# A change to a kernel

A Trainium2 kernel in Tile for eight cores. Each change is traced through the code before it is run; then its result is given, and at the end why.

## The inputs

From the reference program:

~~~python
kernel_name = 'mk_xattn_ffn_d1_seqx_r8_5b2e82'
~~~

The reference program's inputs, by name, type and shape, before any split over the cores:

~~~text
x: bfloat16 [16, 128, 128]
ctx_1024: bfloat16 [16, 128, 128]
L0_xattn_Wq: bfloat16 [128, 128]
L0_xattn_bq: bfloat16 [128]
L0_xattn_Wk: bfloat16 [128, 128]
L0_xattn_bk: bfloat16 [128]
L0_xattn_Wv: bfloat16 [128, 128]
L0_xattn_bv: bfloat16 [128]
L0_xattn_Wo: bfloat16 [128, 128]
L0_xattn_bo: bfloat16 [128]
L0_ffn_w1: bfloat16 [4, 128, 512]
L0_ffn_b1: bfloat16 [4, 512]
L0_ffn_w2: bfloat16 [4, 512, 128]
L0_ffn_b2: bfloat16 [4, 128]
L0_ffn_wr: bfloat16 [128, 4]
L0_ffn_br: bfloat16 [4]
~~~

## The kernel

This version passes the check below.

~~~python
import numpy as np
import concourse.bass as bass
import concourse.tile as tile
from concourse import mybir
from concourse.libnrt import PhysicalAddress, get_dma_mask_from_physical, logical_to_physical_core_id
BF = mybir.dt.bfloat16
F32 = mybir.dt.float32
ALU = mybir.AluOpType
ACT = mybir.ActivationFunctionType
AX = mybir.AxisListType
ET = mybir.EngineType
R8 = float(1.0 / np.sqrt(8.0))
EPS = 1e-5
def _bf16_terms(x, n):
    r = []
    for _ in range(n):
        b = np.float32(np.sqrt(max(x, 0.0)))
        b = (b.view(np.uint32) & np.uint32(0xFFFF0000)).view(np.float32)
        r.append(float(b))
        x -= float(b) ** 2
    return r
EPS3 = _bf16_terms(128 * EPS, 3)
def input_shard_spec():
    sh = (("core_a", "core_b", "hbm"), None, None)
    return {"x": sh, "ctx_1024": sh}
def _bc(ap, axis, n):
    a = ap.unsqueeze(axis)
    shape = list(a.shape)
    shape[axis] = n
    return a.broadcast_to(shape)
def kernel(tc, ins, outs):
    nc = tc.nc
    out = outs[0]
    g = lambda n: ins[n]
    with (
        tc.sbuf_pool(name="sb", bufs=1) as sb,
        tc.psum_pool(name="ps", bufs=2) as ps,
    ):
        with tc.manual_schedule(engines={ET.Activation, ET.DVE, ET.PE, ET.SP, ET.Pool}):
            o_sb = body(tc, nc, g, sb, ps)
        got = nc.dram_tensor("gathered", [8, 2, 128, 128], BF, kind="Internal")
        mark = nc.dram_tensor("mark", [1, 1], BF, kind="Internal")
        halves = [got[:, b, :, :] for b in range(2)]
        res = out[:, :, :].rearrange("(r b) s d -> b r s d", b=2)
        with tc.collective(replica_groups=[list(range(8))], shared_outs=halves, sems=2) as cc:
            for arm in tc.SwitchCoreId([ET.Pool, ET.SP]):
                rank = arm.logical % 8
                root = [logical_to_physical_core_id(arm.logical - rank + r, arm.node_id_4, trn_type="TRN2") for r in range(8)]
                to = PhysicalAddress.from_phys(root[0], node_id=arm.node_id_4)
                mask = get_dma_mask_from_physical(int(arm) % 128, root[0])
                for b in range(2):
                    cc.remote_dma(got[rank, b, :, :], o_sb[b][:], remote_sem=cc.sems[b], pid=to.pnc, routing_id=to.rid, dma_engine_mask=mask)
                if rank == 0:
                    nc.sync.dma_start(out=mark[:, :], in_=o_sb[1][0:1, 0:1])
                    for b in range(2):
                        total = sum(get_dma_mask_from_physical(p, root[0]).bit_count() for p in root)
                        cc.wait_inc(cc.sems[b], total, acquire=[halves[b]])
                        nc.sync.dma_start(out=res[b], in_=halves[b])
def body(tc, nc, g, sb, ps):
    V, S, PE, GP = nc.vector, nc.scalar, nc.tensor, nc.gpsimd
    def T(shape, name, dt=BF):
        return sb.tile(shape, dt, name=name)
    def P(tag, name, dt=F32):
        return ps.tile([128, 512 if dt == F32 else 1024], dt, name=name, tag=tag)
    def mm(o, l, r, start=False, stop=True):
        PE.matmul(o, l, r, start=start, stop=stop, skip_group_check=True)
    x_sb, c_sb = T([128, 2, 128], "x_sb"), T([128, 2, 128], "c_sb")
    wq, wk, wv, wo = (T([128, 128], n) for n in ("wq", "wk", "wv", "wo"))
    w1, w2 = T([128, 4, 512], "w1"), T([128, 4, 4, 128], "w2")
    w1r, w1c = T([128, 4, 512], "w1r"), T([128, 4, 512], "w1c")
    wr, wrr, wrd = T([128, 4], "wr"), T([128, 4], "wrr"), T([128, 4], "wrd", F32)
    wrh, wrl = T([128, 4], "wrh"), T([128, 4], "wrl")
    bqk, boc = T([128, 2], "bqk"), T([128, 1], "boc")
    bor, xb = T([128, 128], "bor"), T([128, 2, 128], "xb", F32)
    epr, bob = T([128, 4], "epr"), T([128, 128], "bob")
    b1T = T([128, 4, 4], "b1T")
    b2p, bvp = T([128, 128], "b2p"), T([128, 128], "bvp")
    D = nc.sync.dma_start
    D(out=wq[:], in_=g("L0_xattn_Wq")[:, :])
    S.dma_start(out=c_sb[:], in_=g("ctx_1024")[:, :, :].rearrange("b s d -> s b d"))
    D(out=x_sb[:], in_=g("x")[:, :, :].rearrange("b s d -> s b d"))
    S.dma_start(out=wk[:], in_=g("L0_xattn_Wk")[:, :])
    D(out=bqk[:, 1:2], in_=g("L0_xattn_bk")[:].unsqueeze(1))
    D(out=bqk[:, 0:1], in_=g("L0_xattn_bq")[:].unsqueeze(1))
    S.preload_act_table_set("natural_log_exp_and_others")
    sh = T([128, 160], "sh")
    ident = sh[:, 15:143]
    blk = T([128, 16], "blk")
    msk = T([128, 16, 16], "msk")
    kte, kto = T([128, 2, 144], "kte"), T([128, 2, 144], "kto")
    row0 = T([128, 128], "row0")
    gb, gbp = T([128, 4, 4], "gb"), T([128, 16, 4], "gbp")
    nmk = T([128, 4, 4, 4], "nmk")
    one, cen = T([128, 4], "one"), T([128, 128], "cen")
    lg = T([128, 2, 8], "lg", F32)
    mhalf, eps, ve = T([128, 1], "mhalf", F32), T([128, 1], "eps", F32), T([128, 2], "ve", F32)
    zz = T([128, 128], "zz")
    xT2 = T([128, 2, 128], "xT2")
    V.memset(zz[:], 0.0)
    V.memset(sh[:], 0.0)
    V.memset(blk[:], 1.0)
    V.memset(msk[:], 0.0)
    V.memset(eps[:], EPS)
    V.memset(kte[:], 0.0)
    V.memset(kto[:], 0.0)
    V.memset(bvp[:], 0.0)
    V.memset(row0[:], 0.0)
    V.memset(row0[0:1, :], 1.0)
    V.memset(xT2[:], 1.0)
    GP.affine_select(out=sh[:], in_=sh[:], pattern=[[-1, 160]], compare_op=ALU.not_equal, fill=1.0, base=15, channel_multiplier=1)
    GP.affine_select(out=blk[:], in_=blk[:], pattern=[[-8, 16]], compare_op=ALU.is_ge, fill=0.0, base=0, channel_multiplier=1)
    GP.affine_select(out=blk[:], in_=blk[:], pattern=[[8, 16]], compare_op=ALU.is_ge, fill=0.0, base=7, channel_multiplier=-1)
    GP.affine_select(out=msk[:], in_=msk[:], pattern=[[-1, 16], [0, 16]], compare_op=ALU.is_ge, fill=-1.0e30, base=0, channel_multiplier=1)
    GP.memset(one[:], 1.0)
    GP.memset(nmk[:], 1.0)
    GP.affine_select(out=nmk[:], in_=nmk[:], pattern=[[1, 4], [0, 4], [-1, 4]], compare_op=ALU.not_equal, fill=0.0, base=0, channel_multiplier=0)
    GP.tensor_scalar(out=cen[:], in0=ident, scalar1=-1.0 / 128, scalar2=None, op0=ALU.add)
    blkq = T([128, 16], "blkq")
    GP.tensor_scalar(out=blkq[:], in0=blk[:], scalar1=bqk[:, 0:1], scalar2=R8, op0=ALU.mult, op1=ALU.mult)
    GP.memset(mhalf[:], -0.5)
    GP.memset(wrl[:], 0.0)
    GP.memset(lg[:], -1.0e30)
    GP.memset(b2p[:], 0.0)
    GP.memset(epr[:], 0.0)
    for i, e in enumerate(EPS3):
        GP.memset(epr[0:1, i:i + 1], e)
    D(out=wv[:], in_=g("L0_xattn_Wv")[:, :])
    D(out=w1[:], in_=g("L0_ffn_w1")[:, :, :].rearrange("e d h -> d e h"))
    D(out=bvp[0:1, :], in_=g("L0_xattn_bv")[:].unsqueeze(0))
    D(out=boc[:], in_=g("L0_xattn_bo")[:].unsqueeze(1))
    D(out=bor[:], in_=g("L0_xattn_bo")[:].unsqueeze(0).broadcast_to([128, 128]))
    D(out=w1r[:], in_=g("L0_ffn_w1")[:, 127, :].unsqueeze(0).broadcast_to([128, 4, 512]))
    D(out=wo[:], in_=g("L0_xattn_Wo")[:, :])
    with nc.allow_non_contiguous_dma("2048 biases"):
        D(out=b1T[:], in_=g("L0_ffn_b1")[:, :].rearrange("e (p j) -> p e j", j=4))
    D(out=w1c[127:128, :, :], in_=g("L0_ffn_b1")[:, :].unsqueeze(0))
    D(out=w2[:], in_=g("L0_ffn_w2")[:, :, :].rearrange("e (h j) d -> h e j d", j=4))
    D(out=wr[:], in_=g("L0_ffn_wr")[:, :])
    D(out=wrr[:], in_=g("L0_ffn_wr")[127, :].unsqueeze(0).broadcast_to([128, 4]))
    D(out=wrh[127:128, :], in_=g("L0_ffn_br")[:].unsqueeze(0))
    D(out=b2p[0:4, :], in_=g("L0_ffn_b2")[:, :])
    ws = T([128, 1], "ws", F32)
    wqc = T([128, 128], "wqc")
    V.tensor_reduce(out=ws[:], in_=wq[:], axis=AX.X, op=ALU.add)
    V.scalar_tensor_tensor(out=wqc[:], in0=ws[:].broadcast_to([128, 128]), scalar=-1.0 / 128, in1=wq[:], op0=ALU.mult, op1=ALU.add)
    cT, xT = T([128, 2, 128], "cT"), T([128, 2, 128], "xT")
    wkT, wvT, wqT = (T([128, 128], n) for n in ("wkT", "wvT", "wqT"))
    woT = T([128, 2, 128], "woT")
    st1 = T([128, 2, 6], "st1", F32)
    mv1 = T([128, 2, 2], "mv1", F32)
    ln1 = T([128, 2], "ln1", F32)
    std1, rst1 = T([128, 2], "std1", F32), T([128, 2], "rst1", F32)
    dmy = P("o", "dmy")
    def warm(n, t):
        for _ in range(n):
            mm(t[:, 384:512], zz[:], zz[:], start=True)
    warm(23, dmy)
    cT_p = P("tr", "cT_p", BF)
    for b in range(2):
        PE.transpose(cT_p[:, b * 128:(b + 1) * 128], c_sb[:, b, :], ident)
    V.tensor_copy(cT[:].rearrange("p b s -> p (b s)"), cT_p[:, 0:256])
    wq_p = P("tr", "wq_p", BF)
    PE.transpose(wq_p[:, 0:128], wqc[:], ident)
    S.copy(wqT[:], wq_p[:, 0:128])
    xT_p = P("o", "xT_p", BF)
    for b in range(2):
        PE.transpose(xT_p[:, b * 128:(b + 1) * 128], x_sb[:, b, :], ident)
    V.tensor_copy(xT[:].rearrange("p b s -> p (b s)"), xT_p[:, 0:256])
    wk_p = P("o", "wk_p", BF)
    PE.transpose(wk_p[:, 0:128], wk[:], ident)
    S.copy(wkT[:], wk_p[:, 0:128])
    for b in range(2):
        V.bn_stats(out=st1[:, b, :], in_=x_sb[:, b, :])
    q_p, k_p = [P("s", "q_p0"), P("s", "q_p1")], [P("h", "k_p0e"), P("h", "k_p0o"), P("o", "k_p1")]
    qT = T([128, 2, 128], "qT")
    warm(3, q_p[0])
    mm(q_p[0][:, 0:128], wqT[:], xT[:, 0, :], start=True)
    for i in range(2):
        mm(k_p[i][:, 0:128], wkT[:], cT[:, 0, :], start=True)
    mm(k_p[2][:, 0:128], wkT[:], cT[:, 1, :], start=True)
    mm(q_p[1][:, 0:128], wqT[:], xT[:, 1, :], start=True)
    V.tensor_scalar(out=kte[:, 0, 15:143], in0=k_p[0][:, 0:128], scalar1=bqk[:, 1:2], scalar2=None, op0=ALU.add)
    for b in range(2):
        V.bn_aggr(out=mv1[:, b, :], in_=st1[:, b, :])
    S.mul(qT[:, 0, :], q_p[0][:, 0:128], R8)
    S.activation(kto[:, 0, 14:142], k_p[1][:, 0:128], ACT.Identity, bias=bqk[:, 1:2])
    pr = [T([128, 16, 128], f"pr{b}") for b in range(2)]
    sc = [None, None]
    def qk_mul(b, r, u0, n):
        base = (kte, kto)[r][:, b, 2 * u0:2 * u0 + 128]
        src = bass.AP(tensor=base.tensor, offset=base.offset, ap=[base.ap[0], [2, n], [1, 128]])
        o = pr[b][:].rearrange("p (u r) s -> p r u s", r=2)[:, r, u0:u0 + n, :]
        V.tensor_tensor(out=o, in0=_bc(qT[:, b, :], 1, n), in1=src, op=ALU.mult)
    def qk_mm(b, r, u0, n):
        if sc[b] is None:
            sc[b] = P("s", f"sc{b}")
        for u in range(u0, u0 + n):
            w = 2 * u + r
            mm(sc[b][:, w * 16:w * 16 + 16], pr[b][:, w, :], blk[:], start=(w == 0), stop=False)
    dg = T([128, 2, 128], "dg")
    kb = T([128, 32], "kb")
    kbw = T([128, 2, 256], "kbw")
    v = T([128, 2, 128], "v")
    def w1_sub(eng, e):
        eng.tensor_tensor(out=w1c[0:127, e, :], in0=w1[0:127, e, :], in1=w1r[0:127, e, :], op=ALU.subtract)
    def wr_sub():
        GP.tensor_tensor(out=wrd[0:127, :], in0=wr[0:127, :], in1=wrr[0:127, :], op=ALU.subtract)
        GP.tensor_copy(wrh[0:127, :], wrd[0:127, :])
        GP.tensor_tensor(out=wrl[0:127, :], in0=wrd[0:127, :], in1=wrh[0:127, :], op=ALU.subtract)
    qk_mul(0, 0, 0, 8)
    qk_mul(0, 1, 0, 4)
    qk_mul(0, 1, 4, 4)
    kb_p, kbw_p = [None, None], [None, None]
    def kb_mm(b):
        kb_p[b] = P("tr", f"kb_p{b}")
        mm(kb_p[b][:, 0:16], kte[:, b, 15:143], blkq[:], start=True)
        S.copy(kb[:, b * 16:(b + 1) * 16], kb_p[b][:, 0:16])
    def kbw_seed(b):
        kbw_p[b] = P("h", f"kbw_p{b}")
        mm(kbw_p[b][:, 0:256], ident, msk[:].rearrange("p w c -> p (w c)"), start=True, stop=False)
    def kbw_mm(b):
        for w in range(16):
            mm(kbw_p[b][:, w * 16:(w + 1) * 16], sh[:, w:w + 128], kb[:, b * 16:(b + 1) * 16], stop=(w == 15))
    def kbw_ev(b):
        S.copy(kbw[:, b, :], kbw_p[b][:, 0:256])
    def fill(n, t):
        for _ in range(n):
            mm(t[:, 384:512], zz[:], zz[:])
    kb_mm(0)
    kbw_seed(0)
    kbw_seed(1)
    S.activation(kte[:, 1, 15:143], k_p[2][:, 0:128], ACT.Identity, bias=bqk[:, 1:2])
    S.mul(qT[:, 1, :], q_p[1][:, 0:128], R8)
    fill(4, kbw_p[1])
    kbw_mm(0)
    S.activation(ln1[:], mv1[:, :, 1], ACT.Ln, bias=eps[:])
    S.activation(std1[:], ln1[:], ACT.Exp, scale=0.5)
    V.tensor_scalar(out=dg[:, 0, :], in0=ident, scalar1=std1[:, 0:1], scalar2=None, op0=ALU.mult)
    GP.tensor_scalar(out=dg[:, 1, :], in0=ident, scalar1=std1[:, 1:2], scalar2=None, op0=ALU.mult)
    kbw_ev(0)
    qk_mul(1, 0, 0, 8)
    qk_mm(0, 0, 0, 8)
    kb_mm(1)
    fill(4, kbw_p[1])
    S.activation(kto[:, 1, 14:142], k_p[2][:, 0:128], ACT.Identity, bias=bqk[:, 1:2])
    S.activation(rst1[:], ln1[:], ACT.Exp, scale=-0.5)
    qk_mm(0, 1, 0, 4)
    wv_p = P("o", "wv_p", BF)
    PE.transpose(wv_p[:, 0:128], wv[:], ident)
    S.copy(wvT[:].rearrange("p (d h) -> p h d", d=8), wv_p[:, 0:128].rearrange("p (h d) -> p h d", d=8))
    qk_mm(0, 1, 4, 4)
    mm(sc[0][:, 0:256], dg[:, 0, :], kbw[:, 0, :], stop=False)
    kbw_mm(1)
    S.activation(bob[:], zz[:], ACT.Identity, bias=boc[:])
    kbw_ev(1)
    nm = T([128, 2, 16], "nm")
    a = [T([128, 16, 16], f"a{b}") for b in range(2)]
    ash = [T([128, 16, 16], f"ash{b}") for b in range(2)]
    def maxes(b):
        V.tensor_reduce(out=nm[:, b, :], in_=sc[b][:, 0:256].rearrange("p (w h) -> p h w", w=16), axis=AX.X, op=ALU.max, negate=True)
        mm(sc[b][:, 0:256], ident, _bc(nm[:, b, :], 1, 16))
        S.activation(a[b][:].rearrange("p w h -> p (w h)"), sc[b][:, 0:256], ACT.Exp, scale=rst1[:, b:b + 1])
    def shifts(b):
        for h in range(2):
            ap_ = P("tr", f"ash_p{b}{h}")
            for w in range(8 * h, 8 * h + 8):
                c = (w - 8 * h) * 16
                mm(ap_[:, c:c + 16], sh[:, 30 - w:158 - w], a[b][:, w, :], start=(c == 0), stop=(c == 112))
            S.copy(ash[b][:, 8 * h:8 * h + 8, :].rearrange("p w h -> p (w h)"), ap_[:, 0:128])
    sm_p = [None]
    def sums(b):
        if sm_p[0] is None:
            sm_p[0] = P("h", "sm_p")
        for w in range(16):
            mm(sm_p[0][:, b * 16:(b + 1) * 16], ident, a[b][:, w, :], start=(w == 0), stop=(w == 15))
    v_p = P("o", "v_p")
    for b in range(2):
        mm(v_p[:, b * 128:(b + 1) * 128], row0[:], bvp[:].rearrange("o (h d) -> o d h", d=8), start=(b == 0), stop=False)
    for b in range(2):
        mm(v_p[:, b * 128:(b + 1) * 128], cT[:, b, :], wvT[:])
    fill(4, v_p)
    maxes(0)
    S.copy(v[:].rearrange("p b c -> p (b c)"), v_p[:, 0:256])
    qk_mm(1, 0, 0, 8)
    qk_mul(1, 1, 0, 8)
    w1_sub(V, 3)
    qk_mm(1, 1, 0, 4)
    qk_mm(1, 1, 4, 4)
    mm(sc[1][:, 0:256], dg[:, 1, :], kbw[:, 1, :], stop=False)
    GP.tensor_tensor(out=xb[:], in0=x_sb[:], in1=_bc(bor[:], 1, 2), op=ALU.add)
    wop = T([128, 128], "wop")
    GP.tensor_copy(wop[:].rearrange("o (d h) -> o d h", d=8), wo[:].rearrange("o (h d) -> o d h", d=8))
    w1_sub(GP, 0)
    w1_sub(GP, 1)
    wr_sub()
    w1_sub(GP, 2)
    shifts(0)
    wo_p = P("o", "wo_p")
    mm(wo_p[:, 0:128], wop[:], ident, start=True)
    mm(wo_p[:, 128:256], wop[:], cen[:])
    S.copy(woT[:].rearrange("p c d -> p (c d)"), wo_p[:, 0:256])
    maxes(1)
    sums(0)
    pv = [T([128, 16, 128], f"pv{b}") for b in range(2)]
    o_p = [None, None]
    def av(b, w0, n):
        V.tensor_tensor(
            out=pv[b][:, w0:w0 + n, :].rearrange("p w (d h) -> p w d h", h=16),
            in0=_bc(v[:, b, :].rearrange("p (d h) -> p d h", h=16), 1, n),
            in1=_bc(ash[b][:, w0:w0 + n, :], 2, 8), op=ALU.mult)
    def av_mm(b, w0, n):
        if o_p[b] is None:
            o_p[b] = P("o", f"o_p{b}")
        for w in range(w0, w0 + n):
            mm(o_p[b][:, 0:128], pv[b][:, w, :], sh[:, w:w + 128], start=(w == 0), stop=(w == 15))
    r16, rc = T([128, 2, 16], "r16", F32), T([128, 2, 128], "rc")
    rT = T([128, 2, 128], "rT", F32)
    oT = T([128, 2, 128], "oT")
    x2_p, x2T_p = [None, None], [None, None]
    sq, rst2 = T([128, 131], "sq"), T([128, 2], "rst2")
    x2, x2T = T([128, 2, 128], "x2", F32), T([128, 2, 128], "x2T", F32)
    def recip(b):
        V.reciprocal(r16[:, b, :], sm_p[0][:, b * 16:(b + 1) * 16])
    def rc_bc(b):
        V.tensor_copy(rc[:, b, :].rearrange("p (d h) -> p d h", h=16), _bc(r16[:, b, :], 1, 8))
    def r_tr(b, ev):
        t = P("tr", f"rT_p{b}")
        mm(t[:, 0:128], rc[:, b, :], ident, start=True)
        ev(rT[:, b, :], t[:, 0:128])
    def norm(b):
        V.tensor_tensor(out=oT[:, b, :], in0=o_p[b][:, 0:128], in1=rT[:, b, :], op=ALU.mult)
    def x2c_seed(b):
        t = x2_p[b] = P("s", f"x2_p{b}")
        mm(t[:, 0:128], xT[:, b, :], cen[:], start=True, stop=False)
        mm(t[:, 0:128], bob[:], cen[:], stop=False)
        mm(t[:, 128:131], row0[:], epr[:, 0:3], stop=False)
    def x2T_seed(b):
        t = x2T_p[b] = P("tr", f"x2T_p{b}")
        mm(t[:, 0:128], cen[:], xT[:, b, :], start=True, stop=False)
        mm(t[:, 0:128], cen[:], bob[:], stop=False)
    def x2c_mm(b):
        mm(x2_p[b][:, 0:128], oT[:, b, :], woT[:, 1, :])
        mm(x2T_p[b][:, 0:128], woT[:, 1, :], oT[:, b, :])
    def ln2_stats(b):
        S.activation(sq[:], x2_p[b][:, 0:131], ACT.Square, scale=float(1.0 / np.sqrt(128.0)), accum_out=ve[:, b:b + 1])
        GP.tensor_tensor(out=rst2[:, b:b + 1], in0=ve[:, b:b + 1], in1=mhalf[:], op=ALU.pow)
    def x2T_ev(b):
        V.tensor_copy(x2T[:, b, :], x2T_p[b][:, 0:128])
    rb_p = [None, None]
    def x2_mm(b, tag):
        t = rb_p[b] = P(tag, f"rb_p{b}")
        mm(t[:, 128:256], oT[:, b, :], woT[:, 0, :], start=True)
    def ln2_norm(b):
        mm(rb_p[b][:, 0:128], rst2[:, b:b + 1].broadcast_to([128, 128]), ident)
        V.tensor_tensor(out=xT2[0:127, b, :], in0=rb_p[b][0:127, 0:128], in1=x2T[0:127, b, :], op=ALU.mult)
    def x2_add(b):
        V.tensor_tensor(out=x2[:, b, :], in0=rb_p[b][:, 128:256], in1=xb[:, b, :], op=ALU.add)
    RT = T([128, 4], "RT")
    top, hs = T([128, 2, 8], "top", F32), T([128, 2], "hs", F32)
    th, gt = T([128, 2, 4], "th", F32), T([128, 2, 4], "gt", F32)
    def router_mm(b):
        l_p = P("tr", f"l_p{b}")
        mm(l_p[:, 0:4], xT2[:, b, :], wrh[:], start=True, stop=False)
        mm(l_p[:, 0:4], xT2[:, b, :], wrl[:])
        return l_p
    def router(b):
        V.max(out=top[:, b, :], in_=lg[:, b, :])
        V.tensor_scalar(out=hs[:, b:b + 1], in0=top[:, b, 0:1], scalar1=top[:, b, 1:2], scalar2=-0.5, op0=ALU.add, op1=ALU.mult)
    def gates(b):
        S.activation(th[:, b, :], lg[:, b, 0:4], ACT.Tanh, bias=hs[:, b:b + 1])
        V.tensor_scalar(out=th[:, b, :], in0=th[:, b, :], scalar1=1.0, scalar2=0.5, op0=ALU.add, op1=ALU.mult)
        V.scalar_tensor_tensor(out=gt[:, b, :], in0=lg[:, b, 0:4], scalar=top[:, b, 1:2], in1=th[:, b, :], op0=ALU.is_ge, op1=ALU.mult)
    yv = {}
    hT = [[T([128, 512], f"hT{b}{e}") for e in range(4)] for b in range(2)]
    acc = T([128, 2, 128], "acc", F32)
    o_sb = [T([128, 128], f"o_sb{b}") for b in range(2)]
    w1j = w1c[:].rearrange("d e (p j) -> d e j p", j=4)
    h_ps = {}
    def gelu(b, e):
        S.activation(hT[b][e][:], h_ps[b, e][:], ACT.Gelu)
    def hw1(b, e, tag, act=True):
        h_p = h_ps[b, e] = P(tag, f"h{b}{e}")
        for j in range(4):
            mm(h_p[:, j * 128:(j + 1) * 128], w1j[:, e, j, :], xT2[:, b, :], start=(j == 0), stop=(j == 3))
        if act:
            gelu(b, e)
    def yseed(b, es, tag):
        t = P(tag, f"y_p{b}{es[0]}")
        for k, e in enumerate(es):
            yv[b, e] = t[:, k * 128:(k + 1) * 128]
            mm(yv[b, e], RT[:, e:e + 1].broadcast_to([128, 128]), ident, start=(k == 0), stop=False)
    def yw2(b, e):
        for j in range(4):
            mm(yv[b, e], hT[b][e][:, j * 128:(j + 1) * 128], w2[:, e, j, :], stop=(j == 3))
    def combine(b, e):
        V.scalar_tensor_tensor(
            out=o_sb[b][:] if e == 3 else acc[:, b, :], in0=yv[b, e], scalar=gt[:, b, e:e + 1],
            in1=x2[:, b, :] if e == 0 else acc[:, b, :], op0=ALU.mult, op1=ALU.add)
    av(0, 0, 4)
    av(0, 4, 4)
    recip(0)
    av(0, 8, 4)
    rc_bc(0)
    av(0, 12, 4)
    av_mm(0, 0, 4)
    shifts(1)
    S.preload_act_table(ACT.Gelu)
    S.activation(gb[:], b1T[:], ACT.Gelu)
    av_mm(0, 4, 4)
    r_tr(0, V.tensor_copy)
    av_mm(0, 8, 4)
    x2c_seed(0)
    av(1, 0, 4)
    av_mm(0, 12, 4)
    norm(0)
    x2T_seed(0)
    sums(1)
    x2c_mm(0)
    ln2_stats(0)
    av(1, 4, 4)
    av(1, 8, 4)
    recip(1)
    x2T_ev(0)
    V.tensor_tensor(out=gbp[:], in0=_bc(gb[:].rearrange("p e j -> p (e j)"), 2, 4), in1=nmk[:].rearrange("p e j f -> p (e j) f"), op=ALU.mult)
    rc_bc(1)
    av_mm(1, 0, 8)
    av_mm(1, 8, 4)
    x2_mm(0, "h")
    av(1, 12, 4)
    ln2_norm(0)
    r_tr(1, S.copy)
    c_p = P("o", "c_p")
    mm(c_p[:, 0:4], b2p[:], one[:], start=True, stop=False)
    for k in range(16):
        mm(c_p[:, 0:4], w2[:, k // 4, k % 4, :], gbp[:, k, :], stop=(k == 15))
    av_mm(1, 12, 4)
    x2_add(0)
    hw1(0, 0, "h")
    x2c_seed(1)
    x2T_seed(1)
    norm(1)
    hw1(0, 1, "h", False)
    V.tensor_copy(RT[:], c_p[:, 0:4])
    x2c_mm(1)
    ln2_stats(1)
    gelu(0, 1)
    x2T_ev(1)
    l0 = router_mm(0)
    V.tensor_copy(lg[:, 0, 0:4], l0[:, 0:4])
    router(0)
    hw1(0, 2, "s")
    yseed(0, (0, 1), "o")
    hw1(0, 3, "h", False)
    x2_mm(1, "tr")
    yw2(0, 0)
    yseed(0, (2, 3), "tr")
    ln2_norm(1)
    x2_add(1)
    gates(0)
    gelu(0, 3)
    yw2(0, 1)
    hw1(1, 0, "h")
    combine(0, 0)
    l1 = router_mm(1)
    V.tensor_copy(lg[:, 1, 0:4], l1[:, 0:4])
    router(1)
    hw1(1, 1, "s")
    yw2(0, 2)
    combine(0, 1)
    hw1(1, 2, "h", False)
    gates(1)
    gelu(1, 2)
    yw2(0, 3)
    combine(0, 2)
    combine(0, 3)
    yseed(1, (0, 1), "o")
    yw2(1, 0)
    hw1(1, 3, "h")
    yw2(1, 1)
    yseed(1, (2,), "s")
    yseed(1, (3,), "h")
    combine(1, 0)
    combine(1, 1)
    yw2(1, 2)
    combine(1, 2)
    yw2(1, 3)
    combine(1, 3)
    return o_sb
~~~

## The check

Each version is built for the chip and then run in the instruction-level simulator with its race detector on. The run must end, and the outputs must be finite and agree with the reference within bounds. A version can fail by a data race, a semaphore race, a deadlock, NaN or inf, wrong values, a read of memory that it has not written, or a refusal by the build. The simulator fills memory that was never written with NaN and refuses most reads of bytes that still belong to an earlier tile. Tile gives a tile its slot at its first write; tiles of one tag take their slots in the order in which the code first writes them, while other ready work may be reordered; a deadlock over slots is found when the kernel is built.

## Change 1, to the kernel above

~~~diff
--- before.py
+++ after.py
@@ -420,61 +420,62 @@
     av(1, 4, 4)
     av(1, 8, 4)
     recip(1)
+    V.tensor_tensor(out=gbp[:], in0=_bc(gb[:].rearrange("p e j -> p (e j)"), 2, 4), in1=nmk[:].rearrange("p e j f -> p (e j) f"), op=ALU.mult)
     x2T_ev(0)
-    V.tensor_tensor(out=gbp[:], in0=_bc(gb[:].rearrange("p e j -> p (e j)"), 2, 4), in1=nmk[:].rearrange("p e j f -> p (e j) f"), op=ALU.mult)
     rc_bc(1)
     av_mm(1, 0, 8)
     av_mm(1, 8, 4)
     x2_mm(0, "h")
+    x2c_seed(1)
     av(1, 12, 4)
     ln2_norm(0)
     r_tr(1, S.copy)
     c_p = P("o", "c_p")
     mm(c_p[:, 0:4], b2p[:], one[:], start=True, stop=False)
-    for k in range(16):
+    for k in range(8):
+        mm(c_p[:, 0:4], w2[:, k // 4, k % 4, :], gbp[:, k, :], stop=False)
+    av_mm(1, 12, 4)
+    l0 = router_mm(0)
+    hw1(0, 0, "h")
+    x2_add(0)
+    V.tensor_copy(lg[:, 0, 0:4], l0[:, 0:4])
+    norm(1)
+    for k in range(8, 16):
         mm(c_p[:, 0:4], w2[:, k // 4, k % 4, :], gbp[:, k, :], stop=(k == 15))
-    av_mm(1, 12, 4)
-    x2_add(0)
-    hw1(0, 0, "h")
-    x2c_seed(1)
     x2T_seed(1)
-    norm(1)
-    hw1(0, 1, "h", False)
-    V.tensor_copy(RT[:], c_p[:, 0:4])
     x2c_mm(1)
     ln2_stats(1)
+    router(0)
+    V.tensor_copy(RT[:], c_p[:, 0:4])
+    x2T_ev(1)
+    hw1(0, 1, "h", False)
+    gates(0)
     gelu(0, 1)
-    x2T_ev(1)
-    l0 = router_mm(0)
-    V.tensor_copy(lg[:, 0, 0:4], l0[:, 0:4])
-    router(0)
     hw1(0, 2, "s")
     yseed(0, (0, 1), "o")
-    hw1(0, 3, "h", False)
+    hw1(0, 3, "h")
+    yw2(0, 0)
     x2_mm(1, "tr")
-    yw2(0, 0)
+    ln2_norm(1)
     yseed(0, (2, 3), "tr")
-    ln2_norm(1)
+    yw2(0, 1)
+    l1 = router_mm(1)
+    combine(0, 0)
+    V.tensor_copy(lg[:, 1, 0:4], l1[:, 0:4])
     x2_add(1)
-    gates(0)
-    gelu(0, 3)
-    yw2(0, 1)
     hw1(1, 0, "h")
-    combine(0, 0)
-    l1 = router_mm(1)
-    V.tensor_copy(lg[:, 1, 0:4], l1[:, 0:4])
     router(1)
-    hw1(1, 1, "s")
+    hw1(1, 1, "s", False)
+    gates(1)
+    gelu(1, 1)
     yw2(0, 2)
     combine(0, 1)
-    hw1(1, 2, "h", False)
-    gates(1)
-    gelu(1, 2)
+    hw1(1, 2, "h")
     yw2(0, 3)
     combine(0, 2)
-    combine(0, 3)
     yseed(1, (0, 1), "o")
     yw2(1, 0)
+    combine(0, 3)
     hw1(1, 3, "h")
     yw2(1, 1)
     yseed(1, (2,), "s")
~~~

### Trace

1. Hunk contents, in order.
 - The `gbp` multiply moves ahead of `x2T_ev(0)` (DVE, SBUF only).
 - `x2c_seed(1)` (tag "s") moves up to just after `x2_mm(0, "h")`.
 - The 16-step `c_p` accumulation (tag "o") is split into 8 and 8. `av_mm(1, 12, 4)`, `router_mm(0)` (tag "tr"), `hw1(0, 0, "h")`, `x2_add(0)`, the `lg[:, 0]` copy and `norm(1)` sit between the halves.
 - `x2T_seed(1)` (tag "tr") now follows `l_p0`.
 - `router(0)`, the `RT` copy, `x2T_ev(1)`, `gates(0)` and `gelu(0, 1)` change places. `hw1(0, 3, "h")` now issues its own gelu.
 - `yw2(0, 0)` goes before `x2_mm(1, "tr")`, and `ln2_norm(1)` before `yseed(0, (2, 3), "tr")`.
 - `yw2(0, 1)`, `l1 = router_mm(1)`, `combine(0, 0)` and the `lg[:, 1]` copy now come ahead of `x2_add(1)`.
 - `hw1(1, 1, "s", False)` defers its gelu until after `gates(1)`. `hw1(1, 2, "h")` issues its own. `combine(0, 3)` moves after `yw2(1, 0)`.

2. Ground for the slot counts. `tc.psum_pool(name="ps", bufs=2)` gives each of the tags "o", "tr", "s" and "h" two slots. `P` makes each tile 2 KiB per partition, that is one bank, so four tags fill all eight banks. A third tile of a tag has to wait for the last access to an earlier one. The body is under `tc.manual_schedule` with Activation, DVE, PE, SP and Pool all named, so the written order is taken as each engine's order. The Trainium skill states that the ScalarE, VectorE and GpSimdE queues are strict FIFO, and that TensorE matmuls start and complete in program order (page "PSUM — Partial Sum Buffer").

3. `gbp`: does it read anything not yet written? `gb` comes from `S.activation(gb[:], b1T[:], ACT.Gelu)` and `nmk` from Pool, both earlier. `x2T_ev(0)` is delayed by one DVE instruction, and nothing before it on DVE needs its result. Closed.

4. Split `c_p`: does another matmul clear its bits midway? `c_p` owns a whole "o" bank. The intervening matmuls write `o_p1` (the other "o" bank), `l_p0` ("tr") and `h00` ("h"). Only `mm(c_p[:, 0:4], b2p[:], one[:], start=True, ...)` starts the group; k=0, k=7, k=8 and k=15 all add. Column 3 of `w2` indexing runs `k // 4, k % 4`, so k=8 gives (2, 0) and k=15 gives (3, 3). The `RT` copy comes after k=15. The sum is complete and its bank is undisturbed.

5. Tag "s". The order is `sc0`, `sc1`, `x2_p0`, `x2_p1`, `h02`, `h11`, `y_p12`. `x2_p1` takes the bank of `sc1`, whose last reader is the Exp in `maxes(1)`, long before. `h02` needs `ln2_stats(0)`, `h11` needs the Square in `ln2_stats(1)`, and `y_p12` needs `gelu(0, 2)`. All are issued earlier. The earlier seed only holds its bank longer.

6. Tag "h". The order is `sm_p`, `rb_p0`, `h00`, `h01`, `h03`, `h10`, `h12`, `h13`, `y_p13`. `h00` replaces `sm_p`, last read by `recip(1)`, already issued. `h01` replaces `rb_p0`, last read by `x2_add(0)`, now after `hw1(0, 0, "h")` but before `hw1(0, 1, "h", False)`; that DVE add waits for no `h` tile. `h03` replaces `h00` (`gelu(0, 0)`), `h10` replaces `h01` (`gelu(0, 1)`), `h12` replaces `h03`, `h13` replaces `h10`, and `y_p13` replaces `h12`. Every release precedes its request.

7. Tag "o". The order is `o_p0`, `o_p1`, `c_p`, `y_p00`, `y_p10`. `c_p` needs `norm(0)`, `y_p00` needs `norm(1)`, and `y_p10` needs the `RT` copy. All three come earlier in the code.

8. Tag "tr", first part. After `rT_p0` and `x2T_p0` come `rT_p1`, `l_p0`, `x2T_p1`, `rb_p1`, `y_p02`, `l_p1`. With slots counted from `rT_p0` at 0:
 - `x2T_p0` 1 and `rT_p1` 0.
 - `l_p0` 1, released by `x2T_ev(0)`, which is earlier on DVE.
 - `x2T_p1` 0, released by the `S.copy` of `r_tr(1, S.copy)`.
 - `rb_p1` 1, released by the `lg[:, 0, 0:4]` copy.
 - `y_p02` 0, released by `x2T_ev(1)`.

 So far each release is issued before the request.

9. Tag "tr", last tile. When `router_mm(1)` first writes `l_p1`, are both slots still held? Slot 1 holds `rb_p1`. Its readers are the multiply in `ln2_norm(1)` (columns 0:128) and `x2_add(1)`: `in0=rb_p[b][:, 128:256]`. Slot 0 holds `y_p02`, whose readers are `combine(0, 2)` and `combine(0, 3)`. The first release available is therefore `x2_add(1)`. The new DVE order reads:
 `combine(0, 0)`
 `V.tensor_copy(lg[:, 1, 0:4], l1[:, 0:4])`
 `x2_add(1)`
 The copy reads `l_p1`, so it waits for the PE matmuls of `router_mm(1)`. Those wait for a "tr" slot, which waits for `x2_add(1)`, which stands behind the copy on DVE. The other slot's readers stand further back still, and `combine(0, 2)` also needs `yw2(0, 2)`, behind `router_mm(1)` on PE. The chain is closed: PE waits on DVE and DVE waits on PE.

10. Does the earlier order show the same count? There, `x2_add(1)` directly followed `ln2_norm(1)`, ahead of `gates(0)`, `combine(0, 0)` and the copy of `l1`, so slot 1 was free when `l_p1` asked. The move of that one line past the copy creates the cycle. Only if DVE work were pulled ahead of its written place could `x2_add(1)` run first; its inputs `rb_p1` and `xb` are ready, but `ET.DVE` is named in the manual schedule.

11. Remaining places. `gates(0)` reads `hs` and `lg` after `router(0)`. `gelu(1, 1)` follows `hw1(1, 1, "s", False)`. `yw2(1, 1)` comes after both. `combine(0, 3)` precedes `combine(1, 0)`, and `acc[:, 0]` stays in order 0, 1, 2, 3. No value changes, and no unwritten read appears.

12. Weighing. Arithmetic, accumulation groups and the tags "o", "s" and "h" hold. Tag "tr" needs a third bank at `router_mm(1)` while `rb_p1` and `y_p02` are both live, and each release lies behind a DVE copy of the very tile being requested. This holds on any schedule that keeps the written order, and a slot deadlock is found at build time. The forecast is a deadlock.

Verdict before the run: it deadlocks (chance of passing: 5 in 100).

### Result

The version deadlocked.

~~~text
concourse.bass_interp.DeadlockException: Deadlock detected!
Tile l_p1_672 (needed by I-673, InstMatmult from kernel.py::66) is waiting for a slot of tag 'tr' of pool 'ps' (bufs=2); all of that tag's slots are held by rb_p1_661, y_p02_665.
If the tiles on a line above must be live at the same time, raise bufs= for their tag or give some of them another tag.
Core 0, ins I-674, InstMatmult from kernel.py::66 deadlocked waiting for instruction I-673, InstMatmult from kernel.py::66 to start in instruction I-674
Core 0, ins I-676, InstTensorCopy from kernel.py::464 deadlocked waiting for instruction I-674, InstMatmult from kernel.py::66 to complete in instruction I-676
Core 0, ins I-677, InstTensorTensor from kernel.py::357 deadlocked waiting for instruction I-676, InstTensorCopy from kernel.py::464 to start in instruction I-677
Core 0, ins I-679, InstMatmult from kernel.py::66 deadlocked waiting for instruction I-674, InstMatmult from kernel.py::66 to start in instruction I-679
Core 0, ins I-682, InstMatmult from kernel.py::66 deadlocked waiting for instruction I-681, InstMatmult from kernels/tile_own_406
~~~

## Trying a fix

Step 9 of the trace found this fault. `l_p1_672` lacks a "tr" slot because `rb_p1_661` and `y_p02_665` hold both; I-677, the `InstTensorTensor` of line 357, is `x2_add(1)`, queued behind I-676, the copy of line 464. Issuing `x2_add(1)` before `router_mm(1)` supplies the release.

~~~diff
--- before.py
+++ after.py
@@ -460,8 +460,8 @@
     yseed(0, (2, 3), "tr")
     yw2(0, 1)
+    x2_add(1)
     l1 = router_mm(1)
     combine(0, 0)
     V.tensor_copy(lg[:, 1, 0:4], l1[:, 0:4])
-    x2_add(1)
     hw1(1, 0, "h")
     router(1)
~~~

`x2_add(1)` needs only `rb_p1` and `xb`, so it ends without `l_p1` and frees the bank that `router_mm(1)` requests. No tile is added and no tag changes order. The later "h", "s" and "o" requests, recounted, have their last readers issued earlier: `h12` follows `gelu(0, 3)`, `y_p12` follows `gelu(0, 2)`, and `y_p10` follows the `RT` copy. A hidden second fault is the remaining risk, and it looks small. Chance of passing: 94 in 100.

The patched version passed the check.

The run confirms that, with `x2_add(1)` ahead of `router_mm(1)`, "tr" frees a slot in time and that no second fault shows in the check; the patched version was not run on a chip. The patch cures the fault. It gives up one part of the change: `combine(0, 0)` and the `lg[:, 1]` copy now stand behind `x2_add(1)` on DVE.

## Why change 1 failed

The rule comes from the pool's declaration and the check: a tag has `bufs=2` slots, and a third tile waits for the last access to an earlier one. Under a manual schedule that names its engine, the read that frees it must not stand on its engine behind a reader of the third tile. Before the change, `x2_add(1)` stood ahead of the copy of `l1` and freed the slot.

On a chip. The build stops while the instructions are being ordered, so no program exists and nothing reaches a chip.

The trace in hindsight. Step 9 decided it and holds.

Two phrases are false. One is step 6's "that DVE add waits for no `h` tile": `x2_add(0)` reads `rb_p0`, which is a tile of tag "h", and so waits for the matmul of `x2_mm(0, "h")`. That matmul is issued earlier, so the count of step 6 stands. The other is step 4's "Column 3 of `w2` indexing". There `k // 4` and `k % 4` index the second and third dimensions, and k=8 gives (2, 0) as stated. Step 6's "Every release precedes its request" holds when recounted, and the passing run of the patched version agrees with it.

Step 10's reservation about DVE work being pulled ahead is settled by the result: it was not.

To carry over. When a reorder under a manual schedule moves a first write or a last read of the tiles of one tag, list the holders of the tag's slots at each request that it touches, and check that the last reads of one holder wait, through their engine's order or through their inputs, for nothing that needs the requested tile.
